# A change to a kernel

A Trainium2 kernel in raw Bass. Each change is traced through the code before it is run; then its result is given, and at the end why.

## The inputs

From the reference program:

~~~python
kernel_name = 'mk_adaln_ffn_d2_seqx_r8_5cb313'
~~~

The reference program's inputs, by name, type and shape:

~~~text
x: float32 [8, 128, 512]
itok_B_2_6: int32 [8]
condB_coeff: float32 [8]
mask_Bx4096x4096_ik1: int32 [8, 512, 512]
L0_cond_W_gate: float32 [1376, 512]
L0_cond_W_up: float32 [1376, 512]
L0_cond_W_down: float32 [512, 1376]
L0_cond_A_gate: float32 [1, 16, 16, 512]
L0_cond_B_gate: float32 [1, 16, 1376, 16]
L0_cond_A_up: float32 [1, 16, 16, 512]
L0_cond_B_up: float32 [1, 16, 1376, 16]
L0_cond_A_down: float32 [1, 16, 16, 1376]
L0_cond_B_down: float32 [1, 16, 512, 16]
L0_ffn_lora_A: float32 [8, 16, 512]
L0_ffn_lora_B: float32 [8, 512, 16]
L0_ffn_W: float32 [512, 512]
L0_ffn_bias: float32 [512]
L0_ffn_lora_weights: float32 [8]
L1_cond_W: float32 [512, 512]
L1_cond_b: float32 [512]
L1_ffn_A: float32 [64, 16, 512]
L1_ffn_B: float32 [64, 512, 16]
L1_ffn_Wr: float32 [64, 512]
~~~

## The kernel

This version passes the check below. Parts that the changes do not touch are left out, as marked.

~~~python
from contextlib import ExitStack
import numpy as np
import concourse.bass as bass
from concourse import mybir
F32 = mybir.dt.float32
F32R = mybir.dt.float32r
I32 = mybir.dt.int32
ALU = mybir.AluOpType
ACT = mybir.ActivationFunctionType
AX_X = mybir.AxisListType.X
P = 128
BATCH, SEQ, D = 8, 128, 512
T = BATCH * SEQ
KD = D // P
HALF = T // 2
PAIR = 2 * SEQ
NPAIR = BATCH // 2
F = 1376
FT = -(-F // P)
FPAD = FT * P
RANK = 16
ADAPTERS = 16
LORA_SCALE = 0.5
FFN_SCALE = 2.0
MOE_SCALE = 2.0
EXPERTS = 64
TOPK = 16
JT = EXPERTS * RANK // P
PREP = 5
ADD_AFTER = (2, 3, 5, 6, 9, 10)
WC_RAW = 4
# ... lines 32 to 45 stand in the diff
            return ctx.enter_context(nc.semaphore(name))
        def at(name, shape, dtype, offset):
            return nc.alloc_sbuf_tensor_at(name, shape, dtype, offset=base + offset)
        R_CONST = 0
        R_X = R_CONST + 11 * KB // 4
        R_U = R_X + 32 * KB
        R_T = R_U + 40 * KB
        R_S = R_T + 8 * KB
# ... lines 54 to 82 stand in the diff
        glu = at("glu", [P, 2, HALF], F32, R_S)
        act = at("act", [P, FT * 2 * T], F32R, R_ACT)
        st = R_ACT + 40 * KB
        x_raw = at("x_raw", [P, KD, T], F32, st)
        a_raw = at("a_raw", [P, BATCH, KD, 2, RANK], F32, st + 16 * KB)
        a_st = at("a_st", [P, KD * NPAIR, 2, 2, 32], F32R, st + 20 * KB)
        t_raw = at("t_raw", [P, NPAIR, PAIR], F32, st + 28 * KB)
# ... lines 90 to 102 left out
        lb_raw = at("lb_raw", [P, D], F32, R_U + 30 * KB)
# ... lines 104 to 123 left out
        gate_x = at("gate_x", [P, 2, HALF], F32, R_AD)
        am_raw = at("am_raw", [P, 2, KD, P], F32, R_AD + 4 * KB)
        am_hl = at("am_hl", [P, AM_SLOTS, 2, KD, P], F32R, R_X)
        hg_raw = at("hg_raw", [P, 2, HALF], F32, R_AD + 8 * KB)
        hg = [at(f"hg{n}", [P, 2, 2, T], F32R, place) for n, place in enumerate(
            (R_X + 16 * KB, R_ACT, R_ACT + 16 * KB, R_ACT + 32 * KB))]
# ... lines 130 to 144 stand in the diff
        dma_mask = [sem(f"dma_mask{u}") for u in range(WC_RAW)]
        dma_cond_w, dma_l1 = sem("dma_cond_w"), sem("dma_l1")
        dma_am = [sem(f"dma_am{u}") for u in range(2)]
        dma_bm = [sem(f"dma_bm{u}") for u in range(2)]
        dma_out = sem("dma_out")
        x_hi, x_lo = sem("x_hi"), sem("x_lo")
        w_hi, w_lo, b_hi, b_lo = sem("w_hi"), sem("w_lo"), sem("b_hi"), sem("b_lo")
        a_hi, a_lo = sem("a_hi"), sem("a_lo")
        t_ready, t_masked, t_hi, t_lo = sem("t_ready"), sem("t_masked"), sem("t_hi"), sem("t_lo")
        gate_ready, up_ready = sem("gate_ready"), sem("up_ready")
        silu_done, glu_done, act_hi, act_lo = sem("silu_done"), sem("glu_done"), sem("act_hi"), sem("act_lo")
# ... lines 156 to 162 left out
        coeff_done, wc_formed, wc_added = sem("coeff_done"), sem("wc_formed"), sem("wc_added")
# ... lines 164 to 173 left out
        def ranks(b):
            return slice(RANK * (b % 2), RANK * (b % 2) + RANK)
        def a_part(stack, m, h, par):
            return stack[:].rearrange("q (k p) m h r -> q k p m h r", p=NPAIR)[:, :, :, m, h, ranks(par)]
        def a_own(m, par):
            return a_raw[:].rearrange("q (p two) k m r -> q k p two m r", two=2)[:, :, :, par, m]
# ... lines 180 to 203 stand in the diff
                    load_tile(2 * i + 2 + u, u)
            load_tile(FT - 1, 0)
            sp.wait_ge(up_ready, 2 * FT - 2)
            sp.dma_start(la_raw[:], lora_a).then_inc(dma_lora, 16)
            sp.dma_start(lb_raw[:], lora_b).then_inc(dma_lora, 16)
            sp.dma_start(w0_raw[:], w0_t).then_inc(dma_ffn_w, 16)
            sp.wait_ge(up_ready, 2 * FT)
            for f in range(2):
                sp.dma_start(wd_raw[:, f], w_dn[f]).then_inc(dma_wd[f], 16)
            def load_wd(f):
                sp.wait_ge(wd_hi, f - 1)
                sp.wait_ge(wd_lo, f - 1)
                sp.dma_start(wd_raw[:, f % 2], w_dn[f]).then_inc(dma_wd[f % 2], 16)
            def load_mask(b):
# ... lines 218 to 223 left out
                sp.dma_start(wc_raw[b % WC_RAW][:].bitcast(I32), mask_w[b]).then_inc(dma_mask[b % WC_RAW], 16)
            load_wd(2)
            load_wd(3)
            sp.wait_ge(td_ready, NPAIR)
            load_mask(0)
            sp.dma_start(w1_raw[:], w1_t).then_inc(dma_cond_w, 16)
# ... lines 230 to 239 left out
            sp.dma_start(bias1_sb[:], bias1.partition_broadcast(P)).then_inc(dma_l1, 16)
            sp.dma_start(wr_raw[:], wr_t).then_inc(dma_l1, 16)
            load_mask(5)
            sp.wait_ge(d_ready, 2 * KD)
            for s in range(2):
                half = slice(s * HALF, s * HALF + HALF)
                sp.dma_start(x2[:, :, half], x_t[:, :, half]).then_inc(dma_x2[s], 16)
            load_mask(6)
            load_mask(7)
            def load_am(j):
# ... lines 250 to 252 left out
                sp.dma_start(am_raw[:, j % 2], a_moe[j]).then_inc(dma_am[j % 2], 16)
# ... lines 254 to 257 left out
            sp.wait_ge(wc_hi, BATCH)
            sp.wait_ge(wc_lo, BATCH)
            for o in range(2):
                sp.dma_start(bm_raw[:, o], b_moe[o]).then_inc(dma_bm[o], 16)
            for j in range(4, JT):
                load_am(j)
            for o in range(2, KD):
                sp.wait_ge(bm_hi, o - 1)
                sp.wait_ge(bm_lo, o - 1)
                sp.dma_start(bm_raw[:, o % 2], b_moe[o]).then_inc(dma_bm[o % 2], 16)
            for n in range(2 * KD):
                o, s = n // 2, n % 2
                sp.wait_ge(late_banks_free, 4 + n + 1)
                half = slice(s * HALF, s * HALF + HALF)
                sp.dma_start(out[o, :, half], x2[:, o, half]).then_inc(dma_out, 16)
# ... lines 273 to 298 stand in the diff
                own = ad_st[:].rearrange("q (f p) c r -> q f p c r", p=NPAIR)[:, :, b // 2]
                nc.gpsimd.tensor_copy(own[:, :, 0:3, ranks(b)],
                                      ad_raw[:, b].unsqueeze(2).broadcast_to([P, FT, 3, RANK])).then_inc(ad_hi, 1)
# ... lines 302 to 308 stand in the diff
                pool.wait_ge(b_hi, f - 1)
                pool.wait_ge(b_lo, 2 * f - 2)
                load_b(f)
                if f == AD_LOADS_AFTER:
                    load_ad()
                if f == AD_SPLITS_AFTER[0]:
                    pool.wait_ge(dma_ad, 16 * BATCH)
# ... lines 316 to 318 left out
            pool.wait_ge(up_ready, 2 * FT)
            for p in range(NPAIR):
                nc.gpsimd.indirect_dma_start(
                    bd_raw[:, p], None, b_dn,
                    bass.IndirectOffsetOnAxis(ap=row_of[:, 0, p:p + 1], axis=0)).then_inc(dma_bd, 16)
# ... lines 324 to 336 left out
        def _(act_e):
            def copy(out, in_):
                return nc.scalar.activation(out, in_, ACT.Copy)
            def x_high(k, s):
                if s == 0:
                    act_e.wait_ge(dma_x0[k], 16)
                else:
# ... lines 344 to 401 stand in the diff
            copy(la_hl[:, 0], la_raw[:]).then_inc(lora_hi, 1)
            act_e.wait_ge(lb_scaled, 1)
            copy(lb_hl[:, 0], lb_raw[:]).then_inc(lora_hi, 1)
            evacuate(FT - 1, 0)
            def wd_high(f):
                act_e.wait_ge(dma_wd[f % 2], 16 * (f // 2 + 1))
                if f < 2:
                    act_e.wait_ge(up_ready, 2 * FT)
                else:
                    act_e.wait_ge(down_tiles, f - 1)
                copy(wd_hl[:, f % 2, 0], wd_raw[:, f % 2]).then_inc(wd_hi, 1)
            def form(b):
                act_e.wait_ge(dma_mask[b % WC_RAW], 16 * (b // WC_RAW + 1))
                act_e.wait_ge(coeff_done, 2)
                wc = wc_raw[b % WC_RAW]
                nc.scalar.activation(wc[:], wc[:].bitcast(I32), ACT.Identity, bias=coeff_neg[:, b:b + 1],
                                     scale=coeff2[:, b:b + 1]).then_inc(wc_formed, 1)
            def wc_high(b):
# ... lines 420 to 428 left out
                copy(wc_hl[b % PREP][:, 0], wc_raw[b % WC_RAW][:]).then_inc(wc_hi, 1)
            def xs_high(b):
                act_e.wait_ge(x2_done, KD if b < BATCH // 2 else 2 * KD)
                if b >= 2:
                    act_e.wait_ge(c_ready, b - 1)
                copy(xs_hl[:, b % 2, 0], x2[:, :, b * SEQ:b * SEQ + SEQ]).then_inc(xs_hi, 1)
            def ct_high(b):
                act_e.wait_ge(ct_ready, b + 1)
                copy(c_hl[:, 0, :, b * SEQ:b * SEQ + SEQ],
                     ps[:, 2 + b % 2].rearrange("p (o t) -> p o t", t=SEQ)).then_inc(ct_hi, 1)
# ... lines 439 to 498 left out
            def hg_high(n):
                j, s = H_ORDER[n]
                act_e.wait_ge(hg_mul, n + 1)
                copy(hg[j // 2][:, j % 2, 0, s * HALF:s * HALF + HALF], hg_raw[:, n % 2]).then_inc(hg_hi, 1)
            def bm_high(o):
# ... lines 504 to 506 left out
                copy(bm_hl[:, o % 2, 0], bm_raw[:, o % 2]).then_inc(bm_hi, 1)
# ... lines 508 to 522 left out
        def _(dve):
            def low(out, whole, high):
                return nc.vector.tensor_tensor(out, whole, high.bitcast(F32), ALU.subtract)
            def x_low(k, s):
                n = KD * s + k
                dve.wait_ge(x_hi, n + 1)
# ... lines 529 to 558 stand in the diff
                for par in range(2):
                    dve.wait_ge(a_hi, 2 * m + par + 1)
# ... lines 561 to 598 stand in the diff
                low(wd_hl[:, f % 2, 1], wd_raw[:, f % 2], wd_hl[:, f % 2, 0]).then_inc(wd_lo, 1)
            wd_low(0)
            wd_low(1)
            dve.wait_ge(act_lo, 2 * FT)
            dve.wait_ge(dma_ffn_w, 16)
            for p in range(NPAIR):
                dve.wait_ge(td_ready, p + 1)
                nc.vector.tensor_tensor(td_raw[:, p], ps[:, 4 + p, 0:PAIR], block_mask, ALU.mult).then_inc(td_masked, 1)
                for k in W0_AFTER[p]:
                    dve.wait_ge(w0_ready, k + 1)
                    nc.vector.tensor_tensor(w0_raw[:, k], w0_raw[:, k], ps[:, k % 2], ALU.add).then_inc(w0_sum, 1)
            for p in range(NPAIR):
                dve.wait_ge(td_hi, p + 1)
                low(td_st[32:64, p], td_raw[32:64, p], td_st[32:64, p]).then_inc(td_lo, 1)
            for k in range(KD):
                dve.wait_ge(w0_hi, k + 1)
                low(w0_hl[:, 1, k], w0_raw[:, k], w0_hl[:, 0, k]).then_inc(w0_lo, 1)
            dve.wait_ge(bd_hi, 1)
            low(bd_st[64:96], bd_raw[64:96], bd_st[64:96]).then_inc(bd_lo, 1)
# ... lines 618 to 630 left out
            def wc_low(b):
                dve.wait_ge(wc_hi, b + 1)
                low(wc_hl[b % PREP][:, 1], wc_raw[b % WC_RAW][:], wc_hl[b % PREP][:, 0]).then_inc(wc_lo, 1)
            def wc_low_half(b, n):
                ks = slice(2 * n, 2 * n + 2)
                if n == 0:
                    dve.wait_ge(wc_hi, b + 1)
                done = low(wc_hl[b % PREP][:, 1, ks], wc_raw[b % WC_RAW][:, ks], wc_hl[b % PREP][:, 0, ks])
# ... lines 639 to 648 left out
            def ct_low(b):
                dve.wait_ge(ct_hi, b + 1)
                cols = slice(b * SEQ, b * SEQ + SEQ)
# ... lines 652 to 658 left out
            def route_first8(s):
                dve.wait_ge(score_ready, s + 1)
                step(nc.vector.tensor_copy(score[:], ps[:, 5, 0:4 * EXPERTS].rearrange("p (t e) -> p t e", t=4)))
                for t in range(4):
                    last = nc.vector.max(top8[:, t, 0], score[:, t])
# ... lines 664 to 666 left out
                for t in range(4):
                    last = nc.vector.match_replace(left1[:, t], top8[:, t, 0], score[:, t], NEG)
                step(last)
            def route_next8():
                for t in range(4):
                    last = nc.vector.max(top8[:, t, 1], left1[:, t])
                step(last)
                for t in range(4):
                    last = nc.vector.match_replace(left2[:, t], top8[:, t, 1], left1[:, t], NEG)
                step(last)
                step(nc.vector.tensor_tensor(left2[:], left2[:], score[:], ALU.not_equal))
            def route_gates(s):
# ... lines 679 to 684 left out
                for t in range(4):
                    last = nc.vector.tensor_scalar(
# ... lines 687 to 727 left out
            def hg_gate(n):
# ... lines 729 to 734 left out
                nc.vector.tensor_tensor(hg_raw[:, n % 2], ps[:, n % 4], gate_x[:, s],
                                        ALU.mult).then_inc(hg_mul, 1)
            def hg_low(n):
# ... lines 738 to 740 left out
                low(hg[j // 2][:, j % 2, 1, half], hg_raw[:, n % 2], hg[j // 2][:, j % 2, 0, half]).then_inc(hg_lo, 1)
# ... lines 742 to 764 left out
        def _(pe):
            def mm3(out, w_high, w_low, m_high, m_low, start, stop):
                nc.tensor.matmul(out, w_high, m_high, start=start, stop=False)
                nc.tensor.matmul(out, w_high, m_low, start=False, stop=False)
                return nc.tensor.matmul(out, w_low, m_high, start=False, stop=stop)
            def halves(s):
                return slice(s * HALF, s * HALF + HALF)
            def project(slot, bank, m, s, first=False, part=range(KD)):
                for k in part:
# ... lines 774 to 781 stand in the diff
                                            b_st[slot][:, 2 * s + h, m], t_st[:, 2 * s + h, m],
                                            start=False, stop=h == 1)
                last.then_inc(up_ready if m else gate_ready, 1)
            pe.wait_ge(warm_set, 1)
# ... lines 786 to 858 stand in the diff
            pe.wait_ge(ad_hi, BATCH)
            pe.wait_ge(ad_lo, BATCH)
            pe.wait_ge(glu_done, 2 * FT - 2)
            for p in range(NPAIR):
                for f in range(FT):
                    pe.wait_ge(act_hi, 2 * f + p // 2 + 1)
                    pe.wait_ge(act_lo, 2 * f + p // 2 + 1)
                    stack = ad_st[:, NPAIR * f + p].rearrange("p c r -> p (c r)")
                    for h in range(2):
                        last = nc.tensor.matmul(ps[:, 4 + p, 0:PAIR], stack,
                                                act_part(f, h, p * PAIR, PAIR),
                                                start=(f == 0 and h == 0), stop=(f == FT - 1 and h == 1))
                last.then_inc(td_ready, 1)
                if p == 0:
                    pe.wait_ge(lora_hi, 2)
                    pe.wait_ge(lora_lo, 2)
                    pe.wait_ge(glu_done, 2 * FT - 1)
                for k in W0_AFTER[p]:
                    if k >= 2:
                        pe.wait_ge(w0_sum, k - 1)
                    cols = slice(k * P, k * P + P)
                    mm3(ps[:, k % 2], la_hl[:, 0, cols], la_hl[:, 1, cols], lb_hl[:, 0], lb_hl[:, 1], True,
                        True).then_inc(w0_ready, 1)
            pe.wait_ge(glu_done, 2 * FT)
            for f in range(FT):
                pe.wait_ge(wd_hi, f + 1)
                pe.wait_ge(wd_lo, f + 1)
                for s in range(2):
                    if f == 0:
                        if s == 0:
                            pe.wait_ge(w0_sum, KD)
                        else:
                            pe.wait_ge(td_masked, NPAIR)
                    for o in range(KD):
                        cols = slice(o * P, o * P + P)
                        last = mm3(ps[:, 4 * s + o], wd_hl[:, f % 2, 0, cols], wd_hl[:, f % 2, 1, cols],
                                   act_part(f, 0, s * HALF, HALF), act_part(f, 1, s * HALF, HALF), f == 0, False)
                        if f == FT - 1:
# ... lines 897 to 900 left out
                            for h in range(2):
                                last = nc.tensor.matmul(ps[:, 4 * s + o, h * PAIR:h * PAIR + PAIR],
# ... lines 903 to 909 left out
            for s in range(2):
                pe.wait_ge(d_lo, KD * s + KD)
                for o in range(KD):
                    cols = slice(o * P, o * P + P)
                    for k in range(KD):
                        last = mm3(ps[:, 4 * s + o], w0_hl[:, 0, k, cols], w0_hl[:, 1, k, cols],
                                   d_hl[:, 0, k, halves(s)], d_hl[:, 1, k, halves(s)], k == 0, k == KD - 1)
                    last.then_inc(x2_ready, 1)
            def cond(b):
# ... lines 919 to 926 left out
                for k in range(KD):
                    last = mm3(ps[:, b % 2], xs_hl[:, b % 2, 0, k], xs_hl[:, b % 2, 1, k],
                               wc_hl[b % PREP][:, 0, k], wc_hl[b % PREP][:, 1, k], k == 0, k == KD - 1)
                last.then_inc(c_ready, 1)
            def turn(b):
# ... lines 932 to 934 left out
                for o in range(KD):
                    last = nc.tensor.transpose(ps[:, 2 + b % 2, o * SEQ:o * SEQ + SEQ],
                                               c_tok[:, b % 2, o * P:o * P + P], ident)
                last.then_inc(ct_ready, 1)
            def scores(s):
# ... lines 940 to 944 left out
                for k in range(KD):
                    for h in range(2):
                        last = nc.tensor.matmul(ps[:, 4], wr_st[:, k].rearrange("p h e -> p (h e)"),
# ... lines 948 to 950 left out
            def turn_scores(s):
                pe.wait_ge(s_copied, s + 1)
                for t in range(4):
                    last = nc.tensor.matmul(ps[:, 5, t * EXPERTS:(t + 1) * EXPERTS], s_sb[:, t * P:t * P + P],
                                            ident2, start=True, stop=True)
                last.then_inc(score_ready, 1)
            def turn_gates(s):
# ... lines 958 to 960 left out
                for t in range(4):
                    last = nc.tensor.transpose(ps[:, 6, t * P:t * P + P],
                                               gate2[:, t].rearrange("p c e -> p (c e)"), ident)
                last.then_inc(gate_tr, 1)
            def experts(n, part=range(KD)):
# ... lines 966 to 970 left out
                for k in part:
                    last = mm3(ps[:, n % 4], am_hl[:, j % AM_SLOTS, 0, k], am_hl[:, j % AM_SLOTS, 1, k],
# ... lines 973 to 983 left out
            pe.wait_ge(c_done, BATCH - 1)
# ... lines 985 to 991 left out
            pe.wait_ge(ct_lo, BATCH)
# ... lines 993 to 999 left out
            with pe.Fori(0, KD // 2) as i:
                for u in range(2):
# ... lines 1002 to 1004 left out
                    for s in range(2):
                        pe.wait_ge(late_banks_free, 2 * o + s + 1)
                        pe.wait_ge(hg_lo, HALF_TAIL + AM_SLOTS * s)
                        for j in range(JT):
                            last = mm3(ps[:, 4 + 2 * u + s], bm_hl[:, u, 0, j], bm_hl[:, u, 1, j],
                                       hg[j // 2][:, j % 2, 0, halves(s)], hg[j // 2][:, j % 2, 1, halves(s)], j == 0, j == JT - 1)
                        last.then_inc(o_ready, 1)
def constants():
    row, col = np.arange(P)[:, None], np.arange(PAIR)[None, :]
    own = (row % 32) // RANK == col // SEQ
    eye = np.eye(P)
    return np.concatenate([LORA_SCALE * own, eye, eye[:, :EXPERTS] + eye[:, EXPERTS:]], 1).astype(np.float32)
def rows_of_tiles():
# ... lines 1018 to 1023 stand in the diff
           L0_cond_A_gate, L0_cond_B_gate, L0_cond_A_up, L0_cond_B_up, L0_cond_A_down, L0_cond_B_down,
           L0_ffn_lora_A, L0_ffn_lora_B, L0_ffn_W, L0_ffn_bias, L0_ffn_lora_weights, L1_cond_W, L1_cond_b,
           L1_ffn_A, L1_ffn_B, L1_ffn_Wr):
    import concourse.bacc as bacc
    from concourse.bass_utils import run_bass_kernel_spmd
    def pad_f(w, axis):
        widths = [(0, 0)] * w.ndim
        widths[axis] = (0, FPAD - F)
# ... lines 1032 to 1048 stand in the diff
        "a_gu": a_gu.reshape(2, ADAPTERS, RANK, KD, P).transpose(1, 4, 3, 0, 2).reshape(ADAPTERS, P, KD * 2 * RANK),
        "a_dn": pad_f(a["L0_cond_A_down"][0], 2).reshape(ADAPTERS, RANK, FT, P).transpose(0, 3, 2, 1)
        .reshape(ADAPTERS, P, FT * RANK),
        "b_gu": b_gu.reshape(2, ADAPTERS, RANK, FT, P).transpose(3, 1, 2, 0, 4).reshape(FT * ADAPTERS * RANK, 2 * P),
# ... lines 1053 to 1067 stand in the diff
    args = [nc.dram_tensor(k, v.shape, mybir.dt.from_np(v.dtype), kind="ExternalInput").ap() for k, v in ins.items()]
    out = nc.dram_tensor("out", (KD, P, T), F32, kind="ExternalOutput").ap()
    build(nc, *args, out)
    r = run_bass_kernel_spmd(nc, [ins], core_ids=[0])
    return r.results[0]["out"].reshape(D, T).T.reshape(BATCH, SEQ, D)
~~~

## The check

Each version is built for the chip and then run in the instruction-level simulator with its race detector on. The run must end, and the outputs must be finite and agree with the reference within bounds. A version can fail by a data race, a semaphore race, a deadlock, NaN or inf, wrong values, a read of memory that it has not written, or a refusal by the build. The simulator fills memory that was never written with NaN and refuses most reads of bytes that still belong to an earlier tile. The race detector takes semaphore waits and drains, with what follows from them, as order. Queue order serves between TensorE's matmuls and transposes, except in the row-tile case below; on another engine it does not order a compute instruction's write after an earlier compute instruction's read, whatever the distance. It also counts as data races, when nothing orders them, two engines on one PSUM bank and 32-partition quadrant, reads included; two matmuls from different row tiles of one tiling mode into one bank and quadrant; and two Pool instructions in which different Q7 cores both read or both write the same 16 partitions, the cores being counted from each operand's start partition. A wait on an engine's compute instruction covers its earlier compute instructions. Most reads of SBUF or PSUM bytes last written under another tensor's name are refused, padding included.

## Change 1, to the kernel above

~~~diff
--- before.py
+++ after.py
@@ -32,14 +32,15 @@
 W0_AFTER = ((0, 1), (2,), (3,), ())
 NEG = -3.0e38
 WARM_UP = 10
+A_BY_SP = 6
 AD_LOADS_AFTER = 3
 AD_SPLITS_AFTER = (5, 6, 7, 8)
 KB = 1024
 AM_SLOTS = 4
 H_ORDER = [(j + dj, s) for j in range(0, JT, AM_SLOTS) for s in range(2) for dj in range(AM_SLOTS)]
 HALF_TAIL = len(H_ORDER) - AM_SLOTS
-def build(nc, x_t, itok, itok_rows, row_base, coeff, mask_w, w_gu, w_dn, a_gu, a_dn, b_gu, b_dn,
-          lora_a, lora_b, lora_w, w0_t, bias0, w1_t, bias1, wr_t, a_moe, b_moe, consts, out):
+def build(nc, x_t, small_in, mask_w, w_gu, w_dn, a_gu, a_dn, b_gu, b_dn,
+          lora_a, lora_b, w0_t, w1_t, bias1, wr_t, a_moe, b_moe, consts, out):
     with ExitStack() as ctx:
         base = -(-nc.sbuf_base // 32) * 32
         def sem(name):
@@ -54,29 +55,30 @@
         R_AD = R_S + 4 * KB
         R_ACT = R_AD + 32 * KB
         assert base + R_ACT + 88 * KB <= nc.sbuf_usable_end
-        const_sb = at("const_sb", [P, 448], F32, R_CONST)
+        const_sb = at("const_sb", [P, 464], F32, R_CONST)
         block_mask = const_sb[:, 0:PAIR]
         ident = const_sb[:, PAIR:PAIR + P]
         ident2 = const_sb[:, PAIR + P:PAIR + P + EXPERTS]
-        small = R_CONST + 448 * 4
-        bias0_sb = at("bias0_sb", [P, KD], F32, small)
-        lora_w_sb = at("lora_w_sb", [P, 1], F32, small + 32)
-        coeff_sb = at("coeff_sb", [P, BATCH], F32, small + 64)
-        coeff2 = at("coeff2", [P, BATCH], F32, small + 96)
-        coeff_neg = at("coeff_neg", [P, BATCH], F32, small + 128)
-        itok_sb = at("itok_sb", [1, BATCH], I32, small + 160)
-        top8 = at("top8", [P, 4, 2, 8], F32, small + 192)
-        gate_sum = at("gate_sum", [P, 4], F32, small + 448)
-        gate_inv = at("gate_inv", [P, 4], F32, small + 480)
-        itok_own = at("itok_own", [P, NPAIR], I32, small + 512)
-        itok_first = at("itok_first", [P, NPAIR], I32, small + 544)
-        row_sb = at("row_sb", [P, FT, NPAIR], I32, small + 576)
-        row_of = at("row_of", [P, FT, NPAIR], I32, small + 768)
+        bias0_sb = const_sb[:, 448:448 + KD]
+        lora_w_sb = const_sb[:, 448 + KD:448 + KD + 1]
+        coeff_sb = const_sb[:, 448 + KD + 1:448 + KD + 1 + BATCH]
+        small = R_CONST + 464 * 4
+        small_sb = at("small_sb", [P, 64], I32, small)
+        itok_own = small_sb[:, 0:NPAIR]
+        itok_all = small_sb[:, NPAIR:NPAIR + BATCH]
+        row_sb = small_sb[:, NPAIR + BATCH:NPAIR + BATCH + FT * NPAIR].rearrange("q (f p) -> q f p", p=NPAIR)
+        row_of = at("row_of", [P, FT, NPAIR], I32, small + 256)
+        itok_first = at("itok_first", [P, NPAIR], I32, small + 448)
+        coeff2 = at("coeff2", [P, BATCH], F32, small + 480)
+        coeff_neg = at("coeff_neg", [P, BATCH], F32, small + 512)
+        top8 = at("top8", [P, 4, 2, 8], F32, small + 544)
+        gate_sum = at("gate_sum", [P, 4], F32, small + 800)
+        gate_inv = at("gate_inv", [P, 4], F32, small + 832)
         def slots(name, shape, dtype, offset):
             return [at(f"{name}{u}", shape, dtype, R_U + 20 * KB * u + offset) for u in range(2)]
         x_hl = at("x_hl", [P, 2, KD, T], F32R, R_X)
-        w_hl = slots("w_hl", [P, 2, 2, KD, P], F32R, 0)
-        w_raw = slots("w_raw", [P, 2, KD, P], F32, 8 * KB)
+        w_hl = slots("w_hl", [P, 2, KD, 2, P], F32R, 0)
+        w_raw = slots("w_raw", [P, KD, 2, P], F32, 8 * KB)
         b_raw = slots("b_raw", [P, NPAIR, 2, P], F32, 12 * KB)
         b_st = slots("b_st", [P, NPAIR, 2, P], F32R, 16 * KB)
         t_st = at("t_st", [P, NPAIR, 2, PAIR], F32R, R_T)
@@ -130,15 +132,16 @@
         bm_raw = at("bm_raw", [P, 2, JT, P], F32, R_U + 32 * KB)
         bm_hl = at("bm_hl", [P, 2, 2, JT, P], F32R, R_AD + 16 * KB)
         ps = ctx.enter_context(nc.psum_tensor("ps", [P, 8, 512], F32))
-        dma_itok, dma_const, dma_small = sem("dma_itok"), sem("dma_const"), sem("dma_small")
-        dma_w_first = [[sem(f"dma_w_first{u}_{k}") for k in range(KD)] for u in range(2)]
-        dma_rows, row_step = sem("dma_rows"), sem("row_step")
+        dma_const, dma_small = sem("dma_const"), sem("dma_small")
+        dma_w_first = [[sem(f"dma_w_first{u}_{c}") for c in range(3)] for u in range(2)]
+        w0_used = sem("w0_used")
+        row_step = sem("row_step")
         warm_set = sem("warm_set")
         dma_x0 = [sem(f"dma_x0_{k}") for k in range(KD)]
         dma_x1 = [sem(f"dma_x1_{k}") for k in range(KD)]
         dma_w = [sem(f"dma_w{u}") for u in range(2)]
         dma_b = [sem(f"dma_b{u}") for u in range(2)]
-        dma_a, dma_ad = sem("dma_a"), sem("dma_ad")
+        dma_a, dma_a_pool, dma_ad = sem("dma_a"), sem("dma_a_pool"), sem("dma_ad")
         dma_wd = [sem(f"dma_wd{u}") for u in range(2)]
         dma_bd, dma_lora, dma_ffn_w = sem("dma_bd"), sem("dma_lora"), sem("dma_ffn_w")
         dma_x2 = [sem(f"dma_x2_{s}") for s in range(2)]
@@ -180,24 +183,23 @@
         block = ctx.enter_context(nc.Block())
         @block.sync
         def _(sp):
-            for k in range(KD):
+            def load_x0(k):
                 sp.dma_start(x_raw[:, k, 0:HALF], x_t[:, k, 0:HALF]).then_inc(dma_x0[k], 16)
-            for k in range(KD):
-                sp.dma_start(w_raw[1][:, :, k], w_gu[1, :, :, k]).then_inc(dma_w_first[1][k], 16)
-            for k in range(KD):
-                sp.dma_start(x_raw[:, k, HALF:T], x_t[:, k, HALF:T]).then_inc(dma_x1[k], 16)
-            sp.wait_ge(dma_itok, 16)
-            for b in range(BATCH):
-                adapter = sp.value_load(itok_sb[0:1, b:b + 1], min_val=0, max_val=ADAPTERS - 1)
+            for k in range(2):
+                load_x0(k)
+            for u in range(2):
+                sp.dma_start(w_raw[u][:, 1], w_gu[u, :, 1]).then_inc(dma_w_first[u][1], 16)
+            for k in range(2, KD):
+                load_x0(k)
+            sp.wait_ge(dma_small, 16)
+            for b in range(A_BY_SP):
+                adapter = sp.value_load(itok_all[0:1, b:b + 1], min_val=0, max_val=ADAPTERS - 1)
                 sp.dma_start(a_raw[:, b].rearrange("q k m r -> q (k m r)"),
                              a_gu[bass.ds(adapter, 1)]).then_inc(dma_a, 16)
             sp.dma_start(const_sb[:], consts).then_inc(dma_const, 16)
-            sp.dma_start(bias0_sb[:], bias0).then_inc(dma_small, 16)
-            sp.dma_start(lora_w_sb[:], lora_w).then_inc(dma_small, 16)
-            sp.dma_start(coeff_sb[:], coeff.partition_broadcast(P)).then_inc(dma_small, 16)
             def load_tile(f, slot):
                 for made in (w_hi, w_lo):
-                    sp.wait_ge(made, 2 * KD + f - 3)
+                    sp.wait_ge(made, KD + f - 2)
                 sp.dma_start(w_raw[slot][:], w_gu[bass.ds(f, 1)]).then_inc(dma_w[slot], 16)
             with sp.Fori(0, (FT - 3) // 2) as i:
                 for u in range(2):
@@ -273,26 +275,30 @@
             sp.wait_ge(dma_out, 16 * 2 * KD)
         @block.gpsimd
         def _(pool):
-            for k in range(2, KD):
-                pool.dma_start(w_raw[0][:, :, k], w_gu[0, :, :, k]).then_inc(dma_w_first[0][k], 16)
-            pool.dma_start(itok_sb[:], itok).then_inc(dma_itok, 16)
-            pool.dma_start(itok_own[:], itok_rows).then_inc(dma_rows, 16)
-            pool.dma_start(row_sb[:], row_base).then_inc(dma_rows, 16)
-            pool.wait_ge(dma_rows, 32)
-            nc.gpsimd.tensor_scalar(itok_first[:], itok_own[:], RANK, None, ALU.mult).then_inc(row_step, 1)
+            pool.dma_start(small_sb[:], small_in).then_inc(dma_small, 16)
+            for u in range(2):
+                pool.dma_start(w_raw[u][:, 2:KD], w_gu[u, :, 2:KD]).then_inc(dma_w_first[u][2], 16)
+            pool.wait_ge(dma_small, 16)
+            nc.gpsimd.tensor_scalar(itok_first[:], itok_own, RANK, None, ALU.mult).then_inc(row_step, 1)
             pool.wait_ge(row_step, 1)
-            nc.gpsimd.tensor_tensor(row_of[:], row_sb[:], itok_first[:].unsqueeze(1).broadcast_to([P, FT, NPAIR]),
+            nc.gpsimd.tensor_tensor(row_of[:], row_sb, itok_first[:].unsqueeze(1).broadcast_to([P, FT, NPAIR]),
                                     ALU.add).then_inc(row_step, 1)
             pool.wait_ge(row_step, 2)
+            for b in range(A_BY_SP, BATCH):
+                adapter = pool.value_load(itok_all[0:1, b:b + 1], min_val=0, max_val=ADAPTERS - 1)
+                pool.dma_start(a_raw[:, b].rearrange("q k m r -> q (k m r)"),
+                               a_gu[bass.ds(adapter, 1)]).then_inc(dma_a_pool, 16)
+            pool.wait_ge(dma_x0[KD - 1], 16)
+            for k in range(KD):
+                pool.dma_start(x_raw[:, k, HALF:T], x_t[:, k, HALF:T]).then_inc(dma_x1[k], 16)
             def load_b(f):
                 for p in range(NPAIR):
                     nc.gpsimd.indirect_dma_start(
                         b_raw[f % 2][:, p].rearrange("q m f -> q (m f)"), None, b_gu,
                         bass.IndirectOffsetOnAxis(ap=row_of[:, f, p:p + 1], axis=0)).then_inc(dma_b[f % 2], 16)
             def load_ad():
-                pool.wait_ge(dma_itok, 16)
                 for b in range(BATCH):
-                    adapter = pool.value_load(itok_sb[0:1, b:b + 1], min_val=0, max_val=ADAPTERS - 1)
+                    adapter = pool.value_load(itok_all[0:1, b:b + 1], min_val=0, max_val=ADAPTERS - 1)
                     pool.dma_start(ad_raw[:, b].rearrange("q f r -> q (f r)"),
                                    a_dn[bass.ds(adapter, 1)]).then_inc(dma_ad, 16)
             def split_ad(b):
@@ -302,7 +308,6 @@
                 pool.wait_ge(ad_hi, b + 1)
                 nc.gpsimd.tensor_tensor(own[:, :, 3, ranks(b)], ad_raw[:, b],
                                         own[:, :, 0, ranks(b)].bitcast(F32), ALU.subtract).then_inc(ad_lo, 1)
-            pool.wait_ge(dma_x1[KD - 1], 16)
             load_b(0)
             load_b(1)
             for f in range(2, FT):
@@ -344,58 +349,78 @@
                     act_e.wait_ge(dma_x1[k], 16)
                 half = slice(s * HALF, s * HALF + HALF)
                 copy(x_hl[:, 0, k, half], x_raw[:, k, half]).then_inc(x_hi, 1)
-            def split_w(f, slot, use):
+            def w_high(f, slot, use):
                 act_e.wait_ge(dma_w[slot], 16 * (use - 1))
-                if not isinstance(f, int) or f >= 2:
+                if isinstance(f, int) and f == 2:
+                    act_e.wait_ge(w0_used, 1)
+                else:
                     act_e.wait_ge(up_ready, 2 * f - 2)
                 copy(w_hl[slot][:, 0], w_raw[slot][:]).then_inc(w_hi, 1)
-            def split_b(f, slot, use):
+            def b_high(f, slot, use):
                 act_e.wait_ge(dma_b[slot], 64 * use)
+                if isinstance(f, int) and f == 2:
+                    act_e.wait_ge(up_ready, 3)
                 copy(b_st[slot][:], b_raw[slot][:]).then_inc(b_hi, 1)
-            def split(f, slot, use):
-                split_w(f, slot, use)
-                split_b(f, slot, use)
-            def evacuate(f, bank, first=False):
+            def silu(n, slot, bank):
+                act_e.wait_ge(gate_ready, n + 1)
+                nc.scalar.activation(glu[:, slot], ps[:, bank], ACT.Silu).then_inc(silu_done, 1)
+            def act_high(n, slot, f, s):
+                act_e.wait_ge(glu_done, n + 1)
+                copy(act[:, bass.ds(f * (2 * T) + s * HALF, HALF)], glu[:, slot]).then_inc(act_hi, 1)
+            def evacuate(f, bank):
                 for s in range(2):
-                    act_e.wait_ge(gate_ready, 2 * f + s + 1)
-                    if not first:
-                        act_e.wait_ge(act_lo, 2 * f + s - 1)
-                    nc.scalar.activation(glu[:, s], ps[:, 4 * bank + 2 * s], ACT.Silu).then_inc(silu_done, 1)
-                    act_e.wait_ge(glu_done, 2 * f + s + 1)
-                    copy(act[:, bass.ds(f * (2 * T) + s * HALF, HALF)], glu[:, s]).then_inc(act_hi, 1)
-            for k in range(2):
-                act_e.dma_start(w_raw[0][:, :, k], w_gu[0, :, :, k]).then_inc(dma_w_first[0][k], 16)
+                    act_e.wait_ge(act_lo, 2 * f + s - 1)
+                    silu(2 * f + s, s, 4 * bank + 2 * s)
+                    act_high(2 * f + s, s, f, s)
+            for u in range(2):
+                act_e.dma_start(w_raw[u][:, 0], w_gu[u, :, 0]).then_inc(dma_w_first[u][0], 16)
             act_e.wait_ge(warm_set, 1)
             nc.scalar.activation(warm[:, P:P + 1], warm[:, 0:1], ACT.Silu)
-            def w_first_high(u, k):
-                act_e.wait_ge(dma_w_first[u][k], 16)
-                copy(w_hl[u][:, 0, :, k], w_raw[u][:, :, k]).then_inc(w_hi, 1)
-            for k in range(KD):
+            def w_first_high(u, ks, part):
+                act_e.wait_ge(dma_w_first[u][part], 16)
+                copy(w_hl[u][:, 0, ks], w_raw[u][:, ks]).then_inc(w_hi, 1)
+            for k in range(2):
                 x_high(k, 0)
-                w_first_high(0, k)
-            for k in range(KD):
-                w_first_high(1, k)
+                for u in range(2):
+                    w_first_high(u, slice(k, k + 1), k)
+            x_high(2, 0)
+            for u in range(2):
+                w_first_high(u, slice(2, KD), 2)
+            x_high(3, 0)
             for k in range(KD):
                 x_high(k, 1)
-            act_e.wait_ge(dma_a, 16 * BATCH)
+            act_e.wait_ge(dma_a, 16 * A_BY_SP)
+            act_e.wait_ge(dma_a_pool, 16 * (BATCH - A_BY_SP))
             for m in range(2):
                 for par in range(2):
                     copy(a_part(a_st, m, 0, par), a_own(m, par)).then_inc(a_hi, 1)
-            split_b(0, 0, 1)
-            for g in range(2):
+            def t_high(g):
                 two = slice(2 * g, 2 * g + 2)
-                act_e.wait_ge(t_masked, 2 * g + 2)
+                act_e.wait_ge(t_masked, g + 1)
                 copy(t_st[0:64, two, 0], t_raw[0:64, two]).then_inc(t_hi, 1)
                 copy(t_st[64:128, two, 1], t_raw[64:128, two]).then_inc(t_hi, 1)
                 copy(t_st[64:96, two, 0], t_raw[0:32, two]).then_inc(t_hi, 1)
                 copy(t_st[0:32, two, 1], t_raw[64:96, two]).then_inc(t_hi, 1)
-            split_b(1, 1, 1)
-            split(2, 0, 2)
-            evacuate(0, 0, first=True)
-            evacuate(1, 1)
+            b_high(0, 0, 1)
+            t_high(0)
+            b_high(1, 1, 1)
+            w_high(2, 0, 2)
+            for u in range(2):
+                silu(u, u, 4 * u)
+            t_high(1)
+            for u in range(2):
+                act_high(u, u, u, 0)
+            act_e.wait_ge(act_lo, 1)
+            silu(2, 0, 2)
+            b_high(2, 0, 2)
+            act_e.wait_ge(act_lo, 2)
+            silu(3, 1, 6)
+            for u in range(2):
+                act_high(2 + u, u, u, 1)
             with act_e.Fori(0, (FT - 3) // 2) as i:
                 for u in range(2):
-                    split(2 * i + 3 + u, 1 - u, i + 2 + u)
+                    w_high(2 * i + 3 + u, 1 - u, i + 2 + u)
+                    b_high(2 * i + 3 + u, 1 - u, i + 2 + u)
                     evacuate(2 * i + 2 + u, u)
             act_e.wait_ge(up_ready, 2 * FT - 2)
             act_e.wait_ge(dma_lora, 32)
@@ -529,30 +554,36 @@
                 half = slice(s * HALF, s * HALF + HALF)
                 low(x_hl[:, 1, k, half], x_raw[:, k, half], x_hl[:, 0, k, half]).then_inc(x_lo, 1)
             def w_low(f, slot):
-                dve.wait_ge(w_hi, 2 * KD + f - 1)
+                dve.wait_ge(w_hi, KD + f)
                 low(w_hl[slot][:, 1], w_raw[slot][:], w_hl[slot][:, 0]).then_inc(w_lo, 1)
             def b_low(f, slot):
                 dve.wait_ge(b_hi, f + 1)
                 for m, rows in enumerate((slice(64, 96), slice(0, 32))):
                     low(b_st[slot][rows, :, m], b_raw[slot][rows, :, m], b_st[slot][rows, :, m]).then_inc(b_lo, 1)
+            def gate(n, slot, bank):
+                dve.wait_ge(silu_done, n + 1)
+                dve.wait_ge(up_ready, n + 1)
+                nc.vector.tensor_tensor(glu[:, slot], glu[:, slot], ps[:, bank], ALU.mult).then_inc(glu_done, 1)
+            def act_low(n, slot, f, s):
+                dve.wait_ge(act_hi, n + 1)
+                low(act[:, bass.ds(f * (2 * T) + T + s * HALF, HALF)], glu[:, slot],
+                    act[:, bass.ds(f * (2 * T) + s * HALF, HALF)]).then_inc(act_lo, 1)
             def evacuate(f, bank):
                 for s in range(2):
-                    dve.wait_ge(silu_done, 2 * f + s + 1)
-                    dve.wait_ge(up_ready, 2 * f + s + 1)
-                    done = nc.vector.tensor_tensor(glu[:, s], glu[:, s], ps[:, 4 * bank + 2 * s + 1], ALU.mult)
-                    done.then_inc(glu_done, 1)
-                    dve.wait_ge(act_hi, 2 * f + s + 1)
-                    low(act[:, bass.ds(f * (2 * T) + T + s * HALF, HALF)], glu[:, s],
-                        act[:, bass.ds(f * (2 * T) + s * HALF, HALF)]).then_inc(act_lo, 1)
+                    gate(2 * f + s, s, 4 * bank + 2 * s + 1)
+                    act_low(2 * f + s, s, f, s)
             nc.vector.memset(warm[:], 0.0).then_inc(warm_set, 1)
-            def w_first_low(u, k):
-                dve.wait_ge(w_hi, KD * u + k + 1)
-                low(w_hl[u][:, 1, :, k], w_raw[u][:, :, k], w_hl[u][:, 0, :, k]).then_inc(w_lo, 1)
-            for k in range(KD):
+            def w_first_low(u, ks, n):
+                dve.wait_ge(w_hi, n)
+                low(w_hl[u][:, 1, ks], w_raw[u][:, ks], w_hl[u][:, 0, ks]).then_inc(w_lo, 1)
+            for k in range(2):
                 x_low(k, 0)
-                w_first_low(0, k)
-            for k in range(KD):
-                w_first_low(1, k)
+                for u in range(2):
+                    w_first_low(u, slice(k, k + 1), 2 * k + u + 1)
+            x_low(2, 0)
+            for u in range(2):
+                w_first_low(u, slice(2, KD), 5 + u)
+            x_low(3, 0)
             for k in range(KD):
                 x_low(k, 1)
             for m in range(2):
@@ -561,38 +592,44 @@
                     low(a_part(a_st, m, 1, par), a_own(m, par), a_part(a_st, m, 0, par)).then_inc(a_lo, 1)
             b_low(0, 0)
             dve.wait_ge(dma_const, 16)
-            def t_mask(p):
-                dve.wait_ge(t_ready, p + 1)
-                nc.vector.tensor_tensor(t_raw[:, p], ps[:, 6 + p % 2, 0:PAIR], block_mask, ALU.mult).then_inc(t_masked, 1)
+            def t_mask(g):
+                dve.wait_ge(t_ready, 2 * g + 2)
+                nc.vector.tensor_tensor(t_raw[:, 2 * g:2 * g + 2], ps[:, 6 + g].rearrange("q (p n) -> q p n", p=2),
+                                        block_mask.unsqueeze(1).broadcast_to([P, 2, PAIR]), ALU.mult).then_inc(t_masked, 1)
             def t_low(g):
                 two = slice(2 * g, 2 * g + 2)
                 dve.wait_ge(t_hi, 4 * g + 2)
                 low(t_st[96:128, two, 0], t_raw[0:32, two], t_st[0:32, two, 0]).then_inc(t_lo, 1)
                 low(t_st[32:64, two, 1], t_raw[64:96, two], t_st[64:96, two, 1]).then_inc(t_lo, 1)
-            for p in range(NPAIR):
-                t_mask(p)
-            for g in range(2):
-                t_low(g)
+            t_mask(0)
+            t_low(0)
             b_low(1, 1)
             w_low(2, 0)
+            t_mask(1)
+            for u in range(2):
+                gate(u, u, 4 * u + 1)
+            t_low(1)
+            for u in range(2):
+                act_low(u, u, u, 0)
+            gate(2, 0, 3)
             b_low(2, 0)
-            evacuate(0, 0)
-            evacuate(1, 1)
+            gate(3, 1, 7)
+            for u in range(2):
+                act_low(2 + u, u, u, 1)
             with dve.Fori(0, (FT - 3) // 2) as i:
                 for u in range(2):
                     w_low(2 * i + 3 + u, 1 - u)
                     b_low(2 * i + 3 + u, 1 - u)
                     evacuate(2 * i + 2 + u, u)
-            dve.wait_ge(dma_small, 48)
             dve.wait_ge(dma_lora, 32)
-            nc.vector.tensor_scalar(lb_raw[:], lb_raw[:], lora_w_sb[:, 0:1], FFN_SCALE, ALU.mult,
+            nc.vector.tensor_scalar(lb_raw[:], lb_raw[:], lora_w_sb, FFN_SCALE, ALU.mult,
                                     ALU.mult).then_inc(lb_scaled, 1)
             dve.wait_ge(lora_hi, 1)
             low(la_hl[:, 1], la_raw[:], la_hl[:, 0]).then_inc(lora_lo, 1)
             dve.wait_ge(lora_hi, 2)
             low(lb_hl[:, 1], lb_raw[:], lb_hl[:, 0]).then_inc(lora_lo, 1)
-            nc.vector.tensor_scalar(coeff2[:], coeff_sb[:], 2.0, None, ALU.mult).then_inc(coeff_done, 1)
-            nc.vector.tensor_scalar(coeff_neg[:], coeff_sb[:], -1.0, None, ALU.mult).then_inc(coeff_done, 1)
+            nc.vector.tensor_scalar(coeff2[:], coeff_sb, 2.0, None, ALU.mult).then_inc(coeff_done, 1)
+            nc.vector.tensor_scalar(coeff_neg[:], coeff_sb, -1.0, None, ALU.mult).then_inc(coeff_done, 1)
             evacuate(FT - 1, 0)
             def wd_low(f):
                 dve.wait_ge(wd_hi, f + 1)
@@ -774,8 +811,9 @@
                     if first:
                         pe.wait_ge(x_hi, KD * s + k + 1)
                         pe.wait_ge(x_lo, KD * s + k + 1)
-                    mm3(ps[:, 4 * bank + 2 * s + m], w_hl[slot][:, 0, m, k], w_hl[slot][:, 1, m, k],
-                        x_hl[:, 0, k, halves(s)], x_hl[:, 1, k, halves(s)], k == 0, False)
+                    last = mm3(ps[:, 4 * bank + 2 * s + m], w_hl[slot][:, 0, k, m], w_hl[slot][:, 1, k, m],
+                               x_hl[:, 0, k, halves(s)], x_hl[:, 1, k, halves(s)], k == 0, False)
+                return last
             def adapt(slot, bank, m, s):
                 for h in range(2):
                     last = nc.tensor.matmul(ps[:, 4 * bank + 2 * s + m, h * PAIR:h * PAIR + PAIR],
@@ -786,73 +824,76 @@
             for _ in range(WARM_UP):
                 nc.tensor.matmul(ps[:, 7, 0:P], warm[:, 0:P], warm[:, 0:P], start=True, stop=True)
             def project_first(u, k):
-                pe.wait_ge(w_hi, KD * u + k + 1)
+                n = 2 * min(k, 2) + u + 1
+                pe.wait_ge(w_hi, n)
                 pe.wait_ge(x_hi, k + 1)
                 for m in range(2):
-                    nc.tensor.matmul(ps[:, 4 * u + m], w_hl[u][:, 0, m, k], x_hl[:, 0, k, halves(0)],
+                    nc.tensor.matmul(ps[:, 4 * u + m], w_hl[u][:, 0, k, m], x_hl[:, 0, k, halves(0)],
                                      start=k == 0, stop=False)
                 pe.wait_ge(x_lo, k + 1)
                 for m in range(2):
-                    nc.tensor.matmul(ps[:, 4 * u + m], w_hl[u][:, 0, m, k], x_hl[:, 1, k, halves(0)],
+                    nc.tensor.matmul(ps[:, 4 * u + m], w_hl[u][:, 0, k, m], x_hl[:, 1, k, halves(0)],
                                      start=False, stop=False)
-                pe.wait_ge(w_lo, KD * u + k + 1)
+                pe.wait_ge(w_lo, n)
                 for m in range(2):
-                    nc.tensor.matmul(ps[:, 4 * u + m], w_hl[u][:, 1, m, k], x_hl[:, 0, k, halves(0)],
+                    nc.tensor.matmul(ps[:, 4 * u + m], w_hl[u][:, 1, k, m], x_hl[:, 0, k, halves(0)],
                                      start=False, stop=False)
-            for u in range(2):
-                for k in range(KD):
-                    project_first(u, k)
-            for k in range(KD):
-                for m in range(2):
-                    project(0, 0, m, 1, first=True, part=range(k, k + 1))
-            pe.wait_ge(a_hi, 4)
-            pe.wait_ge(a_lo, 4)
-            for p in range(NPAIR):
+            def lora_down(p):
                 cols = slice(p * PAIR, p * PAIR + PAIR)
-                if p >= 2:
-                    pe.wait_ge(t_masked, p - 1)
                 for k in range(KD):
                     stack = a_st[:, NPAIR * k + p].rearrange("p m h r -> p (m h r)")
                     for h in range(2):
-                        last = nc.tensor.matmul(ps[:, 6 + p % 2, 0:PAIR], stack, x_hl[:, h, k, cols],
-                                                start=(k == 0 and h == 0), stop=(k == KD - 1 and h == 1))
+                        last = nc.tensor.matmul(ps[:, 6 + p // 2, PAIR * (p % 2):PAIR * (p % 2) + PAIR], stack,
+                                                x_hl[:, h, k, cols], start=(k == 0 and h == 0),
+                                                stop=(k == KD - 1 and h == 1))
                 last.then_inc(t_ready, 1)
-            for m in range(2):
-                pe.wait_ge(t_masked, 3 + m)
-                project(1, 1, m, 1)
-            pe.wait_ge(b_hi, 1)
-            pe.wait_ge(b_lo, 2)
-            for s in range(2):
+            def adapt_first(s):
                 pe.wait_ge(t_hi, 4 * s + 4)
                 pe.wait_ge(t_lo, 2 * s + 2)
+                for u in range(2):
+                    pe.wait_ge(b_hi, u + 1)
+                    pe.wait_ge(b_lo, 2 * u + 2)
+                    for m in range(2):
+                        adapt(u, u, m, s)
+            for k in range(KD):
+                for u in range(2):
+                    project_first(u, k)
+            pe.wait_ge(a_hi, 4)
+            pe.wait_ge(a_lo, 4)
+            for p in range(2):
+                lora_down(p)
+            for k in range(KD):
                 for m in range(2):
-                    adapt(0, 0, m, s)
-            pe.wait_ge(b_hi, 2)
-            pe.wait_ge(b_lo, 4)
-            for s in range(2):
-                for m in range(2):
-                    adapt(1, 1, m, s)
-            def tile_half(f, u, s):
-                pe.wait_ge(silu_done, 2 * f + s - 3)
+                    last = project(0, 0, m, 1, first=True, part=range(k, k + 1))
+            last.then_inc(w0_used, 1)
+            for p in range(2, NPAIR):
+                lora_down(p)
+            adapt_first(0)
+            for m in range(2):
+                pe.wait_ge(t_masked, m + 1)
+                project(1, 1, m, 1)
+            adapt_first(1)
+            def tile_half(f, u, s, gates):
+                pe.wait_ge(silu_done, gates)
                 project(u, u, 0, s)
                 if s == 0:
                     pe.wait_ge(b_hi, f + 1)
                     pe.wait_ge(b_lo, 2 * f + 2)
                 adapt(u, u, 0, s)
-                pe.wait_ge(glu_done, 2 * f + s - 3)
+                pe.wait_ge(glu_done, gates)
                 project(u, u, 1, s)
                 adapt(u, u, 1, s)
+            pe.wait_ge(w_hi, KD + 2)
+            pe.wait_ge(w_lo, KD + 2)
+            for s in range(2):
+                tile_half(2, 0, s, 2 * s + 1)
             with pe.Fori(0, (FT - 3) // 2) as i:
                 for u in range(2):
-                    f = 2 * i + 2 + u
-                    pe.wait_ge(w_hi, 2 * KD + f - 1)
-                    pe.wait_ge(w_lo, 2 * KD + f - 1)
-                    tile_half(f, u, 0)
-                    tile_half(f, u, 1)
-            pe.wait_ge(w_hi, 2 * KD + FT - 2)
-            pe.wait_ge(w_lo, 2 * KD + FT - 2)
-            for s in range(2):
-                tile_half(FT - 1, 0, s)
+                    f = 2 * i + 3 + u
+                    pe.wait_ge(w_hi, KD + f)
+                    pe.wait_ge(w_lo, KD + f)
+                    for s in range(2):
+                        tile_half(f, 1 - u, s, 2 * f + s - 3)
             def act_part(f, h, lo, n):
                 at0 = f * 2 * T + h * T + lo
                 return act[:, at0:at0 + n]
@@ -1018,6 +1059,9 @@
     row = np.arange(P)[:, None, None] % RANK
     tile = ADAPTERS * RANK * np.arange(FT)[None, :, None]
     return np.broadcast_to(row + tile, (P, FT, NPAIR)).astype(np.int32)
+def columns(width, parts):
+    filled = sum(v.shape[1] for v in parts)
+    return np.concatenate(parts + [np.zeros((P, width - filled), parts[0].dtype)], 1)
 def features_first(w, tiles):
     return w.T.reshape(tiles, P, -1).transpose(1, 0, 2)
 def kernel(x, itok_B_2_6, condB_coeff, mask_Bx4096x4096_ik1, L0_cond_W_gate, L0_cond_W_up, L0_cond_W_down,
@@ -1032,17 +1076,17 @@
         return np.pad(w, widths)
     a = {k: np.asarray(v) for k, v in locals().items() if isinstance(v, np.ndarray) or hasattr(v, "dtype")}
     w_gu = np.stack([pad_f(a["L0_cond_W_gate"], 0), pad_f(a["L0_cond_W_up"], 0)])
-    w_gu = w_gu.reshape(2, FT, P, KD, P).transpose(1, 4, 0, 3, 2)
+    w_gu = w_gu.reshape(2, FT, P, KD, P).transpose(1, 4, 3, 0, 2)
     w_dn = pad_f(a["L0_cond_W_down"], 1).T.reshape(FT, P, D)
     b_t = {m: a[f"L0_cond_B_{m}"][0].transpose(0, 2, 1) for m in ("gate", "up", "down")}
     a_gu = np.stack([a["L0_cond_A_gate"][0], a["L0_cond_A_up"][0]])
     b_gu = np.stack([pad_f(b_t["gate"], 2), pad_f(b_t["up"], 2)])
+    itok = a["itok_B_2_6"]
     ins = {
         "x_t": features_first(a["x"].reshape(T, D), KD),
-        "itok": a["itok_B_2_6"].reshape(1, BATCH),
-        "itok_rows": np.tile(np.repeat(a["itok_B_2_6"].reshape(NPAIR, 2).T, RANK, axis=0), (4, 1)),
-        "row_base": rows_of_tiles(),
-        "coeff": a["condB_coeff"].reshape(1, BATCH),
+        "small_in": columns(64, [np.tile(np.repeat(itok.reshape(NPAIR, 2).T, RANK, axis=0), (4, 1)),
+                                np.broadcast_to(itok.reshape(1, BATCH), (P, BATCH)),
+                                rows_of_tiles().reshape(P, FT * NPAIR)]),
         "mask_w": a["mask_Bx4096x4096_ik1"].reshape(BATCH, KD, P, D).transpose(0, 2, 1, 3),
         "w_gu": w_gu,
         "w_dn": w_dn,
@@ -1053,15 +1097,15 @@
         "b_dn": b_t["down"].reshape(ADAPTERS * RANK, D),
         "lora_a": a["L0_ffn_lora_A"].reshape(P, D),
         "lora_b": a["L0_ffn_lora_B"].transpose(0, 2, 1).reshape(P, D),
-        "lora_w": np.repeat(a["L0_ffn_lora_weights"], RANK).reshape(P, 1),
         "w0_t": features_first(a["L0_ffn_W"], KD),
-        "bias0": a["L0_ffn_bias"].reshape(KD, P).T,
         "w1_t": features_first(a["L1_cond_W"], KD),
         "bias1": a["L1_cond_b"].reshape(1, D),
         "wr_t": features_first(a["L1_ffn_Wr"], KD),
         "a_moe": a["L1_ffn_A"].transpose(1, 0, 2).reshape(JT, P, KD, P).transpose(0, 3, 2, 1),
         "b_moe": a["L1_ffn_B"].transpose(2, 0, 1).reshape(JT, P, KD, P).transpose(2, 1, 0, 3),
-        "consts": constants(),
+        "consts": columns(464, [constants(), a["L0_ffn_bias"].reshape(KD, P).T,
+                                np.repeat(a["L0_ffn_lora_weights"], RANK).reshape(P, 1),
+                                np.broadcast_to(a["condB_coeff"].reshape(1, BATCH), (P, BATCH))]),
     }
     ins = {k: np.ascontiguousarray(v) for k, v in ins.items()}
     nc = bacc.Bacc("TRN2", target_bir_lowering=False, num_devices=1)
~~~

### Trace

1. Hunks in order.
 - Signature: several small inputs are folded into `small_in` and `consts`; `A_BY_SP = 6` is added.
 - Layout: `const_sb` widens to 464 columns, `small_sb` is new, and `w_hl` and `w_raw` become k-major.
 - Semaphores: `dma_w_first[u][c]` has three parts per slot; `w0_used` and `dma_a_pool` are new; `dma_itok` and `dma_rows` are gone.
 - SP: new order of x and w loads, six adapter loads, and `load_tile` thresholds on `w_hi`/`w_lo`.
 - Pool: loads of `small_sb`, `w_raw[u][:, 2:KD]`, two adapters and the x second half.
 - ACT: `w_first_high` in parts, split helpers, and a new order for tiles 0 to 2.
 - DVE: matching order, `w_low` threshold, and a wider `t_mask`.
 - PE: k-outer first projection, `lora_down` with two pairs per bank (6 and 7), `adapt_first`, `tile_half(…, gates)`, and tile thresholds.
 - Host: columns packed, `w_gu` transposed k-major.

2. Layout. Is there an overlap in the small area? `small` is 464*4 = 1856. `small_sb` takes 256 bytes and needs 4+8+44 = 56 of 64 words. `row_of` is at 256 to 432, `itok_first` 448 to 464, `coeff2` 480 to 512, `coeff_neg` 512 to 544, `top8` 544 to 800, `gate_sum` 800 to 816, `gate_inv` 832 to 848. The end is 2704, below `R_X` = 2816. This closes. Host columns: 256+128+64 = 448, then 4+1+8 = 461, padded to 464 by `columns`, so every byte of `const_sb` is written under its own name.

3. Small reads. `itok_all` is read on SP after `sp.wait_ge(dma_small, 16)` and on Pool after `pool.wait_ge(dma_small, 16)`; one DMA feeds that semaphore. On DVE, `lora_w_sb` and `coeff_sb` follow `dve.wait_ge(dma_const, 16)`. The removed wait of 48 is therefore replaced. Adapter loads count 6*16 on `dma_a` and 2*16 on `dma_a_pool`, and ACT waits for both full counts. Closed.

4. First tiles: the `w_hi` count. With D = 512 and P = 128, KD = 4. ACT runs `for k in range(2)` with two `w_first_high` calls each, giving increments 1 to 4 in order (u0,k0), (u1,k0), (u0,k1), (u1,k1). Then `w_first_high(u, slice(2, KD), 2)` gives 5 for slot 0 and 6 for slot 1. DVE uses `2 * k + u + 1` and `5 + u`; PE uses `2 * min(k, 2) + u + 1`. All three agree. The first tiles therefore leave `w_hi` and `w_lo` at 6, and `w_high(2, 0, 2)` is increment 7.

5. Does the steady threshold match? Before the change the first tiles gave 8, tile 2 was the ninth, and `w_low` waited `2 * KD + f - 1` = 9: exact. Now `dve.wait_ge(w_hi, KD + f)` with f = 2 is 6, but tile 2's high part is increment 7. At f = 3 the wait is 7 while the increment is 8; at f = 10 it is 14 against 15. The wait is one short on every trip.

6. Does another DVE wait cover `w_low(2, 0)`? The waits ahead of it are `t_mask(0)`, `t_low(0)` with `t_hi` 2, and `b_low(1, 1)` with `b_hi` 2. On ACT, `b_high(1, 1, 1)` comes just before `w_high(2, 0, 2)`, so `b_hi` = 2 says nothing about the latter. DVE then reads `w_hl[0][:, 0]` while ACT may be writing it. It also reads `w_raw[0]` with no wait on `dma_w[0]`, and writes `w_hl[0][:, 1]` with no wait on `w0_used`, since the only link to both was the missing increment 7. Nothing orders these accesses.

7. The same offset on SP: `sp.wait_ge(made, KD + f - 2)` is 4 for f = 2, slot 0. Slot 0's last split is increment 5, which reads `w_raw[0][:, 2:KD]` after Pool's DMA into those bytes (`dma_w_first[0][2]`). At 4, only k = 0 and k = 1 are known to be split. `load_tile(2, 0)` writes the whole of `w_raw[0]`, so it is unordered against that ACT read, the DVE read and Pool's DMA itself. Does SP's position help? Its other printed waits are only `dma_small`. The Trainium skill's DMA page says that nothing but the completion semaphore orders two DMAs, so issuing later is no cover. For f = 3 the wait is 5 where 6 is needed, and for f = 4 it is 6 where 7 is needed.

8. PE: `pe.wait_ge(w_hi, KD + 2)` and `w_lo` are 6 before `tile_half(2, 0, …)`. They are already satisfied by the first tiles. A cover by other waits: `t_hi` 8 in `adapt_first(1)` follows `t_high(1)`, which ACT issues after `w_high(2, 0, 2)`, so the high part is covered by the earlier-instructions rule. `t_lo` 4 likewise follows `w_low(2, 0)` on DVE. Tile 2 on PE is therefore saved by accident. In the loop, f = 3 waits for 7 with `gates` = 3; `b_hi` 4 is on ACT after `w_high(3)` but is waited for only after `project(u, u, 0, 0)`. That projection reads `w_hl[1]` possibly before tile 3 is split: another race.

9. Remaining places. PSUM: `lora_down(1)` starts in bank 6 after pair 0's group has finished. The Trainium skill's PSUM page says that a first matmul clears bits, not data, so pair 0's sums remain. `t_mask(0)` waits for `t_ready` 2, and bank 7 takes pairs 2 and 3. `project(1, 1, m, 1)` into bank 6+m waits for `t_masked` m+1. `tile_half` gates for tile 2 are 1 and 3: banks 0 and 2 are released by silu 0 and silu 2, and banks 1 and 3 by gates 0 and 2. These hold.

10. Deadlock check. `w_high(2)` needs `w0_used`, which PE gives before `adapt_first(0)`; `b_high(2)` needs `up_ready` 3, from `adapt_first(1)`, whose `t_hi` 8 and `t_lo` 4 come from `t_high(1)` and `t_low(1)`, both earlier. No cycle appears. Low thresholds only release sooner.

11. Weighing. Operands, space and counts elsewhere close. The steady `w_hi`/`w_lo` thresholds are one too small on SP, DVE and PE. The earliest is `load_tile(2, 0)` overwriting `w_raw[0][:, 2:KD]`; another, later, is `w_low(2, 0)` against `w_high(2, 0, 2)`. Neither has an order on any schedule, so the detector should report a data race; wrong values would only be a consequence.

Verdict before the run: it fails with a data race (chance of passing: 3 in 100).

### Result

The version failed with a data race.

~~~text
RaceCondition: Single-core race (core 0)
WRITE(w_raw0_61) without proper synchronization with prior op READ(w_raw0_61) which is DVE instruction #9, but this WRITE is only synchronized with DVE instructions through #7. The current op is SDMA packets on HWDGE queue of SP (qSPDynamicHW) engines 0,1,2,3,4,5,6,7,8,9,10,11,12,13,14,15 (#13 on engine 0).
Prior Instruction I-1177 : DVE TensorTensor wait:S[w_hi]>=5 out=[dt.float32r@w_hl0_59_set+1536:[[2048, 128], [1, 512]]] in=[dt.float32@w_raw0_61_set+512:[[1024, 128], [1, 512]], dt.float32@w_hl0_59_set+512:[[2048, 128], [1, 512]]] op=AluOpType.subtract  update:S[w_lo]++1
Current Instruction I-235 :  SP DMACopy out=[dt.float32@w_raw0_61_set:[[1024, 128], [1, 1024]], R64[SP_bcreg0_lo:SP_bcreg0_hi]] in=[dt.float32@w_gu_set:R[SP_tmp_233][[1024, 128], [1, 1024]], R64[SP_bcreg0_lo:SP_bcreg0_hi]] queue=qSPDynamicHW mode=Copy oob_is_err=True cce_op=AluOpType.bypass single_packet=False ant_dge_precooked=True  update:S[dma_w0]+=16
~~~

## Trying a fix

Step 7 found this: `load_tile(2, 0)` is I-235, and its `w_lo` wait of 4 covers DVE only through #7. The read I-1177, DVE #9, gives increment 5. Steps 5 and 8 name the same slip on DVE and PE, so every threshold must rise by one.

~~~diff
--- before.py
+++ after.py
@@ -200,5 +200,5 @@
             def load_tile(f, slot):
                 for made in (w_hi, w_lo):
-                    sp.wait_ge(made, KD + f - 2)
+                    sp.wait_ge(made, KD + f - 1)
                 sp.dma_start(w_raw[slot][:], w_gu[bass.ds(f, 1)]).then_inc(dma_w[slot], 16)
             with sp.Fori(0, (FT - 3) // 2) as i:
@@ -555,5 +555,5 @@
                 low(x_hl[:, 1, k, half], x_raw[:, k, half], x_hl[:, 0, k, half]).then_inc(x_lo, 1)
             def w_low(f, slot):
-                dve.wait_ge(w_hi, KD + f)
+                dve.wait_ge(w_hi, KD + f + 1)
                 low(w_hl[slot][:, 1], w_raw[slot][:], w_hl[slot][:, 0]).then_inc(w_lo, 1)
             def b_low(f, slot):
@@ -884,6 +884,6 @@
                 project(u, u, 1, s)
                 adapt(u, u, 1, s)
-            pe.wait_ge(w_hi, KD + 2)
-            pe.wait_ge(w_lo, KD + 2)
+            pe.wait_ge(w_hi, KD + 3)
+            pe.wait_ge(w_lo, KD + 3)
             for s in range(2):
                 tile_half(2, 0, s, 2 * s + 1)
@@ -891,6 +891,6 @@
                 for u in range(2):
                     f = 2 * i + 3 + u
-                    pe.wait_ge(w_hi, KD + f)
-                    pe.wait_ge(w_lo, KD + f)
+                    pe.wait_ge(w_hi, KD + f + 1)
+                    pe.wait_ge(w_lo, KD + f + 1)
                     for s in range(2):
                         tile_half(f, 1 - u, s, 2 * f + s - 3)
~~~

Six increments come from the first tiles, so tile f is split at `KD + f + 1`, and its slot's earlier tile at `KD + f - 1`. The waits now match on all three engines. Higher waits could deadlock, but `w_high(2, 0, 2)` needs only `w0_used`, which precedes `adapt_first(0)`, and tile 3 needs `up_ready` 4, given by `adapt_first(1)`. The last wait is 15, the total. A second fault in left-out lines remains possible; a pass is likely. Chance of passing: 87 in 100.

The patched version passed the check.

The pass confirms the raised waits together; no hunk was run alone, and the patched version was not run on a chip. It cures the fault, adds no surplus order and gives up no part of the change. The forecast's "needs only `w0_used`" is false: `w_high` also has `act_e.wait_ge(dma_w[slot], 16 * (use - 1))`. `load_tile(2, 0)` meets it after increment 5, so no cycle forms. The try's "every threshold must rise by one" is too strong: by step 8, `t_hi` 8 and `t_lo` 4 already cover what the PE waits before tile 2 now count, so raising those two keeps the count uniform and adds no order.

## Why change 1 failed

By the check's rules, a wait on a compute instruction's increment covers the counted instruction, that engine's earlier compute instructions and what their own waits cover, but nothing later on that engine. Before the change the first tiles gave eight increments, and `2 * KD + f - 3` = 7 at tile 2 lay past all four splits of slot 0. A chip is exposed too, since nothing else orders the DMA behind that read; the silicon outcome is not run.

The trace in hindsight. Step 7 decided it: it named the SP refill and included the DVE read that the message reports. Step 5 supplied the count, and its offset is what the patched version adds. The hazards of `w_low` on DVE (step 6) and tile 3 on PE (step 8) were not reported in the failing run; the patched version closes them by the count, but no run isolates them. The pass also supports the closings on space, PSUM banks and deadlock, in the simulator only.

To carry over. When a change alters how many pieces increment a shared counter before a steady loop, recount the increments and recompute every threshold with that offset on each engine and in the DMA refill, for both slots.
